# A change to a kernel

A Trainium2 kernel in raw Bass. Each change is traced through the code before it is run; then its result is given, and at the end why.

## The inputs

From the reference program:

~~~python
kernel_name = 'mk_xattn_ffn_d2_seqx_r4_e6f02d'
~~~

The reference program's inputs, by name, type and shape:

~~~text
x: float32 [64, 128, 512]
ctx_2048: float32 [64, 128, 512]
L0_ffn_w_up: float32 [1024, 512]
L0_ffn_w_down: float32 [512, 1024]
L1_ffn_workspace: float32 [16, 512]
L1_ffn_compete_w: float32 [16, 512]
L1_ffn_compete_b: float32 [16]
L1_ffn_write_w: float32 [512, 512]
L1_ffn_write_b: float32 [512]
L1_ffn_in_proj_w: float32 [1536, 512]
L1_ffn_in_proj_b: float32 [1536]
L1_ffn_out_proj_w: float32 [512, 512]
L1_ffn_out_proj_b: float32 [512]
L1_ffn_ig_w: float32 [1, 512]
L1_ffn_ig_b: float32 [1]
L1_ffn_norm_pre_w: float32 [512]
L1_ffn_norm_post_w: float32 [512]
~~~

## The kernel

This version passes the check below. Parts that the changes do not touch are left out, as marked.

~~~python
from contextlib import ExitStack
import concourse.bass as bass
from concourse import mybir
F32 = mybir.dt.float32
BF16 = mybir.dt.bfloat16
ALU = mybir.AluOpType
ACT = mybir.ActivationFunctionType
AX = mybir.AxisListType
def at_least(eng, sem, count):
    if isinstance(count, int) and count <= 0:
        return
    assert isinstance(count, int) or count.min_val >= 1
    eng.wait_ge(sem, count)
class Held:
    def __init__(self, eng, passed):
        self.eng, self.passed = eng, passed
    def wait_ge(self, sem, count):
        self.eng.wait_ge(sem, count)
        if not isinstance(count, int):
            self.eng.sem_inc(self.passed, 1)
# ... lines 21 to 30 left out
class Step:
    GROUPS, SLOTS = 128, 3
    def __init__(self, turn, k):
        self.turn, self.k = turn, k
    def exists(self, ahead):
        return not isinstance(self.turn, int) or 0 <= self.k + ahead < self.GROUPS
    def group(self, ahead):
        return self.turn * 6 + (self.k + ahead)
    def batch(self, ahead):
        return self.turn * 3 + (self.k + ahead) // 2
    def half(self, ahead):
        return (self.k + ahead) % 2
    def slot(self, ahead):
        return (self.k + ahead) // 2 % self.SLOTS
    def lap(self, ahead):
# ... lines 46 to 59 stand in the diff
    def __init__(self, nc, st, w_upT, w_downT, heads_out, recips, hadamard):
        def sb(name, shape, dt):
            return st.enter_context(nc.sbuf_tensor("w_" + name, shape, dt))
        sem = Semaphores(nc, "w_", st)
        KU, KD = w_upT.shape[0] // 128, w_downT.shape[0] // 128
        NU, ND = w_upT.shape[1], w_downT.shape[1]
        assert KU * NU == KD * ND
# ... lines 67 to 74 left out
        self.identf, self.identb = sb("identf", [128, 128], F32), sb("identb", [128, 128], BF16)
# ... lines 76 to 83 left out
def attention0(nc, x, ctx, ctxT, ident, heads_out, ffn):
    B, C, M = x.shape
    D = 16
    H = C // D
    G = 4
    GROUPS = B * H // G
    NT = M // 128
    KROW = 6 * D
    KALL = KROW + 2
    EPS = 1e-5
    NB = Step.SLOTS
    SCALE = float(D) ** -0.5
    assert GROUPS == Step.GROUPS
    with ExitStack() as st:
        def sb(name, shape, dt):
            return st.enter_context(nc.sbuf_tensor("a_" + name, shape, dt))
        def ps(name, shape, dt):
            return st.enter_context(nc.psum_tensor("a_" + name, shape, dt))
        sem = Semaphores(nc, "a_", st)
# ... lines 103 to 114 left out
        V = [sb(f"V{i}", [128, NT, H, 32], F32) for i in range(NB)]
# ... lines 116 to 120 left out
        identf, identb, had = ffn.identf, ffn.identb, ffn.had
# ... lines 122 to 134 left out
        w_step_done, w_floor_done, w_root_done, w_coef_done = map(sem, ("w_step_done", "w_floor_done", "w_root_done", "w_coef_done"))
# ... lines 136 to 151 left out
        SCORES, TURN = G * NT, 4
# ... lines 153 to 160 left out
        def wait_ring(pe, s, use):
            back, before = (0, use - 3) if use >= 3 else (1, use - 3 + SCORES + 1)
            if before == TURN:
                if s.exists(1 - back):
                    pe.wait_ge(max_rows_done, s.group(1 - back) + 1)
            elif s.exists(-back):
                pe.wait_ge(exp_done, s.group(-back) * SCORES + (before if before < TURN else before - 1) + 1)
        @block.sync
        def _(sp):
# ... lines 170 to 174 left out
            def step(s):
# ... lines 176 to 193 left out
                if s.k == -7:
                    sp.dma_start(identf[:, :], ident).then_inc(ident_loaded, 16)
                    sp.dma_start(had[:, 0:128], ffn.hadamard).then_inc(ident_loaded, 16)
                if s.half(4) == 0 and s.exists(4):
# ... lines 198 to 201 left out
                    at_least(held, scores_filled, (b - (NB - 1)) * (2 * SCORES))
                    if s.k != -4:
                        for n, part in enumerate((0, 0, 1, 1, 0, 2)):
# ... lines 205 to 211 stand in the diff
            sp.wait_ge(q_split_done, B)
            sp.wait_ge(k_split_done, B)
            sp.wait_ge(v_done, B)
# ... lines 215 to 225 left out
        def _(pool):
            pool.memset(neg_half[:, :], -0.5).then_inc(preset, 1)
            pool.wait_ge(preset, 1)
            pool.memset(V[0][:, :, :, D:2 * D], 1.0).then_inc(preset, 1)
# ... lines 230 to 232 left out
            def step(s):
                if s.half(6) == 0 and s.exists(6):
# ... lines 235 to 239 left out
                    link(1, pool.tensor_scalar(var_eps[:, :], mean_var[:, i, 1:2], 1.0, EPS, ALU.mult, ALU.add))
# ... lines 241 to 245 left out
                if s.half(6) == 0 and s.exists(6) and s.k != -6:
# ... lines 247 to 250 left out
                    link(4, pool.tensor_scalar(q[:, 0, :], z[:, :], 1.0, 0.0, ALU.mult, ALU.add))
                    link(5, pool.tensor_tensor(rest[:, 0, :], z[:, :], q[:, 0, :], ALU.subtract))
                    link(6, pool.tensor_scalar(q[:, 1, :], rest[:, 0, :], 1.0, 0.0, ALU.mult, ALU.add))
                    pool.tensor_tensor(q[:, 2, :], rest[:, 0, :], q[:, 1, :], ALU.subtract).then_inc(q_split_done, 1)
                    held.wait_ge(q_split_done, b + 1)
                if s.half(5) == 0 and s.exists(5):
# ... lines 257 to 263 left out
                    link(7, pool.tensor_scalar(k[:, 0, :], c_in[i][:, :], 1.0, 0.0, ALU.mult, ALU.add))
                    link(8, pool.tensor_tensor(rest[:, 1, :], c_in[i][:, :], k[:, 0, :], ALU.subtract))
                    link(9, pool.tensor_scalar(k[:, 1, :], rest[:, 1, :], 1.0, 0.0, ALU.mult, ALU.add))
                    pool.tensor_tensor(k[:, 2, :], rest[:, 1, :], k[:, 1, :], ALU.subtract).then_inc(k_split_done, 1)
                    held.wait_ge(k_split_done, b + 1)
                if s.k == -3:
                    for i in range(1, NB):
                        pool.memset(K[i][KROW:KALL, :, :], 1.0).then_inc(preset, 1)
                        pool.wait_ge(preset, 1 + 2 * i)
                        pool.memset(V[i][:, :, :, D:2 * D], 1.0).then_inc(preset, 1)
                        pool.wait_ge(preset, 2 + 2 * i)
                if s.half(3) == 0 and s.exists(3):
                    b, i = s.batch(3), s.slot(3)
                    held.wait_ge(cT_loaded[i], s.lap(3) * 16 + 16)
# ... lines 278 to 284 stand in the diff
            pool.tensor_tensor(w_root[:, :], w_scale[:, 1:2], w_half[:, :], ALU.pow).then_inc(w_root_done, 1)
        @block.vector
        def _(dve):
            held = Held(dve, dve_passed)
            def step(s):
# ... lines 290 to 322 left out
                if s.k == -5:
                    dve.memset(K[0][KROW:KALL, :, :], 1.0).then_inc(first_ones, 1)
                    dve.wait_ge(ident_loaded, 32)
                    dve.tensor_copy(identb[:, :], identf[:, :]).then_inc(ident_ready, 1)
# ... lines 327 to 329 left out
                if 118 <= s.k:
                    j = s.k - 118
                    dve.wait_ge(w_loaded[j % 4], j // 4 * 16 + 16)
                    dve.tensor_reduce(w_sums[:, j // 4, j % 4:j % 4 + 1], w_in[:, j % 4, :], AX.X, ALU.add,
                                      apply_absolute_value=True).then_inc(w_sums_done, 1)
                if 119 <= s.k < 119 + FIRST:
# ... lines 336 to 342 stand in the diff
            dve.tensor_scalar(w_scale[:, :], w_total[:, :], 1.0 / (128 * ffn.N), 1e-5, ALU.mult, ALU.max).then_inc(w_scale_done, 1)
            dve.wait_ge(w_scale_done, 1)
            dve.reciprocal(w_inv[:, :], w_scale[:, :]).then_inc(w_inv_done, 1)
            dve.wait_ge(w_inv_done, 1)
            for j in range(8):
# ... lines 348 to 350 left out
                dve.tensor_scalar(w_in[:, c, :], w_in[:, c, :], w_inv[:, i:i + 1], ROUND, ALU.mult, ALU.add).then_inc(w_rounded, 1)
# ... lines 352 to 365 left out
        def _(pe):
            def step(s):
                for k in range(SCORES):
# ... lines 369 to 403 left out
                    if s.exists(-1) and k % NT == NT - 1:
# ... lines 405 to 407 left out
                            pe.wait_ge(v_done, s.batch(-1) + 1)
                            at_least(pe, out_copied, g)
                        for j in range(G):
# ... lines 411 to 417 stand in the diff
                for k in range(SCORES):
                    if s.exists(0):
                        g, p = s.group(0), s.half(0)
# ... lines 421 to 424 left out
                    if s.exists(-2) and k == 1:
# ... lines 426 to 428 left out
                        act.activation(out_sb[:, p, :], pv_ps[:, :], ACT.Copy).then_inc(out_copied, 1)
# ... lines 430 to 433 left out
                    if s.exists(1) and k == TURN - 1:
# ... lines 435 to 437 left out
                        act.activation(max_rows[:, p, :], turned(s), ACT.Copy).then_inc(max_rows_done, 1)
# ... lines 439 to 441 left out
                        for t in range(2):
                            act.dma_start(Q[i][KROW + t:KROW + t + 1, p * G:(p + 1) * G, :],
                                          max_rows[t * G * NT:(t + 1) * G * NT, p, :]).then_inc(max_rows_in_Q[p], 16)
# ... lines 445 to 451 stand in the diff
    def exists(self, back):
        return not isinstance(self.turn, int) or 0 <= self.k - back < self.n
    def batch(self, back):
        return self.turn * 8 + (self.k - back)
    def slot(self, back, slots):
        return (self.k - back) % slots
# ... lines 458 to 471 stand in the diff
    CK = C // 128
    up, down, coef = ffn.up, ffn.down, ffn.coef
# ... lines 474 to 478 left out
    identf, identb, had = ffn.identf, ffn.identb, ffn.had
    sums, recip = ffn.sums, ffn.recip
    sums_loaded, recips_stored, recip_done = ffn.sums_loaded, ffn.recips_stored, ffn.recip_done
    with ExitStack() as st:
        def sb(name, shape, dt):
            return st.enter_context(nc.sbuf_tensor("b_" + name, shape, dt))
        sem = Semaphores(nc, "b_", st)
        x_in, o_in, r_in = (first + [sb(n, [128, C], F32)] for first, n in zip(ffn.rows_in, ("x_in3", "o_in3", "r_in3")))
# ... lines 487 to 505 left out
        def ps(name, shape, dt):
            return st.enter_context(nc.psum_tensor("b_" + name, shape, dt))
        zT_ps, t1_ps = ps("zT_ps", [128, CK, 128], F32), ps("t1_ps", [128, C], F32)
        qT_ps, hT_ps = ps("qT_ps", [128, IK, 128], BF16), ps("hT_ps", [128, IK, 128], F32)
        t2_ps, out_ps = ps("t2_ps", [128, I], F32), ps("out_ps", [128, C], F32)
# ... lines 511 to 519 left out
        (shift_done, rnd2_done, q2_done, q2T_filled, q2T_done, out_filled, x2_done, pool_passed, dve_passed, sp_passed) = map(
            sem, ("shift_done", "rnd2_done", "q2_done", "q2T_filled", "q2T_done", "out_filled", "x2_done", "pool_passed", "dve_passed", "sp_passed"))
        block = st.enter_context(nc.Block())
        @block.sync
        def _(sp):
# ... lines 525 to 540 left out
            def step(t):
# ... lines 542 to 555 left out
        def _(pool):
# ... lines 557 to 559 left out
            def step(t):
                if t.exists(2):
                    b, j = t.batch(2), t.slot(2, 8)
                    held.wait_ge(moments_done, b + 1)
                    pool.tensor_scalar(var_eps[:, j:j + 1], mean_var[:, j, 1:2], 1.0, EPS, ALU.mult, ALU.add).then_inc(eps_done, 1)
                if t.exists(2):
# ... lines 566 to 569 left out
                    pool.tensor_scalar(shift[:, j:j + 1], mean_var[:, j, 0:1], rstd[:, j:j + 1], -1.0, ALU.mult, ALU.mult).then_inc(shift_done, 1)
# ... lines 571 to 576 left out
                if t.exists(2):
# ... lines 578 to 582 left out
                    pool.tensor_tensor(zo[:, :, 0], zi[:, :, 0], zi[:, :, 1], ALU.add).then_inc(za_done, 1)
                    pool.tensor_tensor(zo[:, :, 1], zi[:, :, 0], zi[:, :, 1], ALU.subtract).then_inc(za_done, 1)
                if t.exists(2):
# ... lines 586 to 589 left out
                    pool.tensor_tensor(zb[:, i, 0:h], za[:, 0:h], za[:, h:C], ALU.add).then_inc(zb_done, 1)
                    pool.tensor_tensor(zb[:, i, h:C], za[:, 0:h], za[:, h:C], ALU.subtract).then_inc(zb_done, 1)
                if t.exists(0):
# ... lines 593 to 596 left out
                    pool.tensor_tensor(x1[:, j, :], x_in[i][:, :], scaled[:, :], ALU.add).then_inc(x1_done, 1)
            pipeline(pool, B, 3, step, lead=10)
        @block.vector
        def _(dve):
# ... lines 601 to 606 left out
            def step(t):
# ... lines 608 to 612 left out
                if t.exists(3):
# ... lines 614 to 619 left out
                    dve.tensor_tensor(w[:, :, 0], v, s[:, :, 1], ALU.add).then_inc(ua_done, 1)
# ... lines 621 to 650 left out
                if t.exists(3):
# ... lines 652 to 655 left out
                    dve.tensor_tensor(u[i][:, 0:h].rearrange("p k d -> p (k d)"), ua[:, 0:I // 2], ua[:, I // 2:I], ALU.add).then_inc(u_done, 1)
# ... lines 657 to 671 left out
                if t.exists(6):
# ... lines 673 to 676 left out
                    dve.scalar_tensor_tensor(x2[:, i, :], out_ps[:, :], out_mul[:, j:j + 1], x1[:, j, :], ALU.mult, ALU.add).then_inc(x2_done, 1)
# ... lines 678 to 689 left out
        def _(pe):
            def step(t):
# ... lines 692 to 719 left out
                if t.exists(6):
                    b, i = t.batch(6), t.slot(6, 2)
                    pe.wait_ge(q2_done, b + 1)
                    pe.wait_ge(q1T_done, min(b + 4, B) if isinstance(b, int) else b + 4)
# ... lines 724 to 744 left out
        def _(act):
            def step(t):
                if t.exists(2):
# ... lines 748 to 750 left out
                    act.activation(q1[:, i, :], rnd1[:, :], ACT.Copy, bias=-ROUND).then_inc(q1_done, 1)
                if t.exists(4):
# ... lines 753 to 755 left out
                    act.activation(rnd2[:, i, :], t2_ps[:, :], ACT.Copy, scale=mul2[:, j:j + 1], bias=ROUND).then_inc(rnd2_done, 1)
# ... lines 757 to 760 left out
                if t.exists(4):
# ... lines 762 to 764 left out
                    act.activation(out_mul[:, j:j + 1], v2[:, j:j + 1], ACT.Copy, scale=kd[:, j:j + 1]).then_inc(out_mul_done, 1)
                if t.exists(0):
                    b, i, j = t.batch(0), t.slot(0, 2), t.slot(0, 8)
                    act.wait_ge(shift_done, b + 1)
# ... lines 769 to 779 left out
                if t.exists(4):
# ... lines 781 to 783 left out
                    act.activation(q2[:, i, :], rnd2[:, i, :], ACT.Copy, bias=-ROUND).then_inc(q2_done, 1)
# ... lines 785 to 792 left out
                if t.exists(1):
# ... lines 794 to 796 left out
                    act.activation(rnd1[:, :], t1_ps[:, :], ACT.Copy, scale=mul1[:, j:j + 1], bias=ROUND).then_inc(rnd1_done, 1)
                if t.exists(0):
# ... lines 799 to 801 left out
                    act.activation(zT[i][:, :, :], zT_ps[:, :, :], ACT.Copy).then_inc(zT_done, 1)
            pipeline(act, B, 5, step, lead=10)
class WorkspaceState:
    def __init__(self, nc, st, x, ident, workspace, compete_wT, compete_b, write_wT, write_b, wq, wkT, wvT, in_proj_cols,
                 out_wT, out_b, pre_cols, norm_post):
        def sb(name, shape, dt=F32):
            return st.enter_context(nc.sbuf_tensor("d_" + name, shape, dt))
        sem = Semaphores(nc, "d0_", st)
        C = x.shape[2]
        S, CK, NB = 16, C // 128, 8
        self.x = x
        self.identf = sb("identf", [128, 128])
# ... lines 814 to 837 left out
        self.z_part_done, self.z_square_done, self.x_ms_done, self.x_r_done = map(
            sem, ("z_part_done", "z_square_done", "x_ms_done", "x_r_done"))
        self.small = [(self.identf[:, :], ident), (self.cw_in[:, :, :], compete_wT.rearrange("(c p) s -> p c s", p=128)),
# ... lines 841 to 851 left out
def causal_attention(nc, x, ctx, ctxT, ident, after, causal_cols, x_out, w):
    B, T, C = x.shape
    H, D = 16, 32
    G = 128 // D
    CK = C // 128
    SCALE = float(D) ** -0.5
    EPS, NEXT_EPS = 1e-5, 1e-6
    with ExitStack() as st:
        def sb(name, shape, dt):
            return st.enter_context(nc.sbuf_tensor("c_" + name, shape, dt))
        def ps(name, shape, dt):
            return st.enter_context(nc.psum_tensor("c_" + name, shape, dt))
        sem = Semaphores(nc, "c_", st)
# ... lines 865 to 870 left out
        V = [sb(f"V{i}", [128, C], F32) for i in range(4)]
        neg_max, bias = sb("neg_max", [128, 2, H], F32), sb("bias", [128, 2, H], F32)
        P = sb("P", [128, 2, H, 128], F32)
        sums = sb("sums", [128, 4, H], F32)
# ... lines 875 to 880 stand in the diff
        after_sb, far = sb("after_sb", [128, 128], F32), sb("far", [128, 128], F32)
        farb = sb("farb", [128, 128], BF16)
# ... lines 883 to 889 stand in the diff
        v_loaded = [sem(f"v_loaded{i}") for i in range(4)]
        x3_stored = [sem(f"x3_stored{i}") for i in range(2)]
        preset, stats_done, moments_done, eps_done, rstd_done, z_done = map(
# ... lines 893 to 900 stand in the diff
        block = st.enter_context(nc.Block())
        @block.sync
        def _(sp):
            sp.dma_start(identf[:, :], ident).then_inc(const_in, 16)
# ... lines 905 to 908 left out
            def step(t):
                if t.exists(0):
# ... lines 911 to 915 left out
                    at_least(held, s_filled, (b - 1) * CK)
                    for h in range(G):
                        sp.dma_start(KD[i][h * D:(h + 1) * D, :, h % 2, :],
# ... lines 919 to 925 stand in the diff
                    held.wait_ge(x3_done, b + 1)
                    sp.dma_start(x_out[b], x3[:, i, :]).then_inc(x3_stored[i], 16)
                if 48 <= t.k < 53:
# ... lines 929 to 938 left out
            pipeline(sp, B, 5, step, ahead=16)
# ... lines 940 to 942 left out
        def _(pool):
# ... lines 944 to 949 left out
            def step(t):
                if t.exists(4):
                    b, i, j = t.batch(4), t.slot(4, 2), t.slot(4, 4)
                    held.wait_ge(o_sum_done, b + 1)
                    pool.tensor_tensor(o_norm[:, :].rearrange("p (h d) -> p h d", d=D), o_sum[:, i].rearrange("p (h d) -> p h d", d=D),
                                       recip[:, j].unsqueeze(2).to_broadcast([128, H, D]), ALU.mult).then_inc(o_norm_done, 1)
                    held.wait_ge(o_norm_done, b + 1)
                    at_least(held, x3_stored[i], t.lap(4, 2) * 16)
                    pool.tensor_tensor(x3[:, i, :], o_norm[:, :], x_in[:, t.slot(4, 8), :], ALU.add).then_inc(x3_done, 1)
                    held.wait_ge(x3_done, b + 1)
                if t.exists(0):
                    b, i = t.batch(0), t.slot(0, 2)
                    held.wait_ge(moments_done, b + 1)
                    pool.tensor_scalar(var_eps[:, :], mean_var[:, i, 1:2], 1.0, EPS, ALU.mult, ALU.add).then_inc(eps_done, 1)
# ... lines 964 to 973 left out
                if t.k == 64:
                    pool.wait_ge(w.moments_done, 8)
                    pool.tensor_scalar(w.var_eps[:, :], w.moments[:, :, 1], 1.0, EPS, ALU.mult, ALU.add).then_inc(w.eps_done, 1)
# ... lines 977 to 983 left out
                    pool.tensor_scalar(w.x_ms[:, :], w.z_square[:, :], 1.0, NEXT_EPS, ALU.mult, ALU.add).then_inc(w.x_ms_done, 1)
# ... lines 985 to 987 left out
            pipeline(pool, B, 5, step, ahead=8)
        @block.vector
        def _(dve):
            dve.wait_ge(const_in, 48)
            dve.tensor_copy(identb[:, :], identf[:, :]).then_inc(const_ready, 1)
            dve.wait_ge(far_turned, 1)
            dve.tensor_scalar(farb[:, :], bank_a[:, 0, :], -2.0 ** 120, None, ALU.mult).then_inc(const_ready, 1)
            held = Held(dve, dve_passed)
            def step(t):
                for c in range(CK):
# ... lines 998 to 1007 left out
                    if t.exists(4) and c == 0:
                        b, i, j = t.batch(4), t.slot(4, 2), t.slot(4, 4)
                        dve.wait_ge(masked_done, b + 1)
                        dve.scalar_tensor_tensor(total[:, j, :], masked[:, j, :], cols[:, 2:3], sums[:, j, :], ALU.mult, ALU.add).then_inc(total_done, 1)
                        dve.wait_ge(total_done, b + 1)
                        at_least(dve, o_norm_done, b - 3)
                        dve.reciprocal(recip[:, j, :], total[:, j, :]).then_inc(recip_done, 1)
                        dve.wait_ge(recip_done, b + 1)
# ... lines 1016 to 1022 stand in the diff
                        dve.tensor_copy(PT[i][:, c * G:(c + 1) * G, :], pT_ps[0][:, :, :]).then_inc(pT_even_done, 1)
                    if t.exists(3) and c == 1:
                        b, j = t.batch(3), t.slot(3, 4)
                        dve.wait_ge(masked_done, b + 1)
                        dve.wait_ge(mv_filled, b + 1)
                        at_least(dve, o_sum_done, b)
                        dve.tensor_tensor(masked_v[:, :].rearrange("p (h d) -> p h d", d=D), bank_a[:, :, :].rearrange("p c (g d) -> p (c g) d", d=D),
                                          masked[:, j].unsqueeze(2).to_broadcast([128, H, D]), ALU.mult).then_inc(masked_v_done, 1)
# ... lines 1031 to 1038 left out
                if t.k == 57:
# ... lines 1040 to 1042 left out
                    dve.tensor_tensor(w.ws_first[:, :], w.ws_in[:, :], w.write_b_row[:, :], ALU.add).then_inc(w.const_ready, 1)
# ... lines 1044 to 1070 left out
            pipeline(dve, B, 5, step, ahead=8)
        @block.tensor
        def _(pe):
            pe.wait_ge(const_in, 48)
            pe.transpose(bank_a[:, 0, :], after_sb[:, :], identf[:, :]).then_inc(far_turned, 1)
            pe.wait_ge(const_ready, 2)
            def step(t):
                for c in range(CK):
# ... lines 1079 to 1093 left out
                    if t.exists(3):
                        b, i = t.batch(3), t.slot(3, 2)
                        pe.wait_ge(exp_done, b * H + (c + 1) * G)
                        at_least(pe, (pT_even_done, pT_odd_done)[c % 2], b * 2 + c // 2)
                        for g in range(G):
                            last = pe.transpose(pT_ps[c % 2][:, g, :], P[:, i, c * G + g, :], identf[:, :])
# ... lines 1100 to 1105 stand in the diff
                        pe.wait_ge(qT_done, min(b + 2, B) if isinstance(b, int) else b + 2)
                        pe.matmul(bank_a[:, :, :], after_sb[:, :], V[t.slot(3, 4)][:, :], start=True, stop=True).then_inc(mv_filled, 1)
                    if t.exists(1) and c == 2:
# ... lines 1109 to 1111 left out
                        for k in range(CK):
                            last = pe.transpose(bank_a[:, k, :], z[:, i, k * 128:(k + 1) * 128], identf[:, :])
                        last.then_inc(qT_filled, 1)
            def products(t, back, c):
                b, i = t.batch(back), t.slot(back, 2)
                if c == 0:
                    at_least(pe, o_sum_done, b)
# ... lines 1119 to 1128 stand in the diff
            act.wait_ge(const_in, 48)
            def step(t):
                for c in range(CK):
                    if t.exists(3) and c % 2 == 1:
                        b, i = t.batch(3), t.slot(3, 2)
                        act.wait_ge(pT_filled, b * CK + c + 1)
                        act.activation(PT[i][:, c * G:(c + 1) * G, :], pT_ps[1][:, :, :], ACT.Copy).then_inc(pT_odd_done, 1)
                    if t.exists(1) and c == 2:
# ... lines 1137 to 1139 left out
                        act.activation(qT[i][:, :, :], bank_a[:, :, :], ACT.Copy).then_inc(qT_done, 1)
                    if t.exists(2):
                        b, i = t.batch(2), t.slot(2, 2)
                        act.wait_ge(bias_done, b * CK + c + 1)
                        if c == 0:
# ... lines 1145 to 1156 stand in the diff
    def __init__(self, q, k, back):
        self.q, self.k = q, k - back
    def exists(self):
        return not isinstance(self.q, int) or 0 <= self.k < self.UNITS
    def n(self):
        return self.q * 4 + self.k
    def pair(self):
        return self.k % 2
    def second(self):
        return self.k % 4 >= 2
    def turn(self):
        return self.q + self.k // 4
# ... lines 1169 to 1180 stand in the diff
    S, K, H = 16, 4, 8
    D = C // H
    CK = C // 128
    NB = 8
    EPS, NORM_EPS = 1e-6, 1e-5
    SCALE = float(D) ** -0.5
    FAR = 3.0e38
    with ExitStack() as st:
        def sb(name, shape, dt=F32):
            return st.enter_context(nc.sbuf_tensor("d_" + name, shape, dt))
        def ps(name, shape, dt=F32):
            return st.enter_context(nc.psum_tensor("d_" + name, shape, dt))
        sem = Semaphores(nc, "d_", st)
        identf, cw_in, cw, pre_col, cb_col, bias_cols = w.identf, w.cw_in, w.cw, w.pre_col, w.cb_col, w.bias_cols
# ... lines 1195 to 1245 left out
        (sc_filled, sc_done, sc_max_done, sc_sub_done, sc_exp_done, sc_sum_done, sc_inv_done, att_done, attT_filled, attT_done) = map(
            sem, ("sc_filled", "sc_done", "sc_max_done", "sc_sub_done", "sc_exp_done", "sc_sum_done", "sc_inv_done", "att_done",
                  "attT_filled", "attT_done"))
        (vo_filled, vo_done, xb_filled, y_done, y_sq_done, y_ms_done, y_r_done, final_done) = map(
# ... lines 1250 to 1257 left out
        assert len(USES) % 3 == 0
# ... lines 1259 to 1267 left out
        def _(sp):
# ... lines 1269 to 1272 left out
            def step(f, u, after):
                if u.exists() and u.second():
                    i = u.pair()
                    def load_first(b):
                        held.wait_ge(out_stored[b % 4], u.eight() * 32 + (b // 4 * 16 + 16))
                        sp.dma_start(x_first[:, b % 4, :], x[u.eight() * NB + b]).then_inc(x_first_loaded[b % 4], 16)
                    def store(b):
                        held.wait_ge(out_ready, u.eight() * NB + (b + 3))
                        sp.dma_start(x_out[u.eight() * NB + b], x_first[:, b % 4, :]).then_inc(out_stored[b % 4], 16)
# ... lines 1282 to 1288 stand in the diff
                            store(b - 1)
                        if 3 <= b < NB - 1:
                            load_first(b + 1)
                    store(NB - 1)
            units(sp, step)
# ... lines 1294 to 1296 left out
        def _(pool):
            held = Held(pool, pool_passed)
            def rms(sq, ms, r, ms_done, r_done, count, cols):
                pool.tensor_scalar(ms, sq, 1.0 / C, EPS, ALU.mult, ALU.add).then_inc(ms_done, 1)
# ... lines 1301 to 1303 left out
            def step(f, u, after):
                if f.exists() and not f.second() and f.k != 0:
                    e = f.eight()
                    held.wait_ge(moments_done, e * NB + NB)
                    pool.tensor_scalar(var_eps[:, :], moments[:, :, 1], 1.0, NORM_EPS, ALU.mult, ALU.add).then_inc(eps_done, 1)
# ... lines 1309 to 1319 left out
                    pool.tensor_scalar(x_ms[:, :], z_square[:, :], 1.0, EPS, ALU.mult, ALU.add).then_inc(x_ms_done, 1)
# ... lines 1321 to 1323 left out
                if f.exists() and f.second():
                    n = f.n()
                    held.wait_ge(x_sq_done, f.eight() * NB + NB)
# ... lines 1327 to 1336 left out
                for b in range(NB):
# ... lines 1338 to 1343 left out
                    if f.exists() and b == 6:
                        n = f.n()
                        held.wait_ge(ws_done, n + 1)
                        pool.tensor_tensor(ws_base[f.pair()][:, :], ws[f.pair()][:, :], write_b_row[:, :], ALU.add).then_inc(ws_base_done, 1)
# ... lines 1348 to 1352 left out
            def add_first(u, b):
                m = u.eight() * NB + b
                held.wait_ge(final_done, u.n() * NB + (b + 1))
                held.wait_ge(x_first_loaded[b % 4], (u.eight() * 2 + (b // 4 + 1)) * 16)
                pool.tensor_tensor(x_first[:, b % 4, :], out_sb[:, b % 2, :], x_first[:, b % 4, :], ALU.add).then_inc(out_ready, 1)
# ... lines 1358 to 1368 left out
        def _(dve):
            held = Held(dve, dve_passed)
            LINKS = 6
            def moments_of(f, half):
                e = f.eight()
                dve.wait_ge(x_loaded[f.pair()][half], f.turn() * 64 + 64)
# ... lines 1375 to 1382 left out
            def step(f, u, after):
# ... lines 1384 to 1386 left out
                def softmax(half):
# ... lines 1388 to 1392 left out
                    dve.tensor_tensor(sc[:, half, :], SC[half][:, :], s_bias[:, half * 4:half * 4 + 4].rearrange("p b c s -> p (b c s)"),
                                      ALU.add).then_inc(sc_done, 1)
# ... lines 1395 to 1398 left out
                def softmax_sum(half):
                    n = u.n()
                    dve.wait_ge(sc_exp_done, n * 2 + (half + 1))
                    dve.tensor_reduce(sc_sum[:, half, :], sc_exp[:, half].rearrange("p (h s) -> p h s", s=S), AX.X, ALU.add).then_inc(sc_sum_done, 1)
# ... lines 1403 to 1405 left out
                def residual(b):
# ... lines 1407 to 1409 left out
                    dve.tensor_tensor(y[:, b % 2, :], xb_ps[b % 2][:, :], X[u.pair()][:, b, :], ALU.add).then_inc(y_done, 1)
                def final(b):
                    m = u.n() * NB + b
                    dve.wait_ge(y_r_done, m + 1)
                    if u.second():
                        dve.wait_ge(out_ready, u.eight() * NB + (b + 1))
# ... lines 1416 to 1419 left out
                def normalise(batches):
                    dve.wait_ge(rstd_done, f.eight() + 1)
# ... lines 1422 to 1424 left out
                first = f.exists() and not f.second() and f.k != 0
# ... lines 1426 to 1445 left out
                if f.exists():
                    n = f.n()
                    held.wait_ge(lg_filled, n + 1)
                    dve.tensor_scalar(lg[:, 0:128], F[U_LG % 3][:, 0:128], cb_col[:, :], None, ALU.add).then_inc(lg_done, 1)
# ... lines 1450 to 1485 left out
                if f.exists():
# ... lines 1487 to 1492 left out
                    dve.tensor_tensor(ws_sum[:, :], F[U_WR % 3][:, :], base[:, :], ALU.add).then_inc(ws_sum_done, 1)
# ... lines 1494 to 1508 left out
                if f.exists():
# ... lines 1510 to 1512 left out
                    dve.tensor_tensor(kd[:, :, :, :], F[U_K % 3][:, :].rearrange("p (c b s) -> p c b s", c=CK, s=S),
                                      bias_cols[:, 1].unsqueeze(2).unsqueeze(3).to_broadcast([128, CK, NB, S]), ALU.add).then_inc(kd_done, 1)
# ... lines 1515 to 1518 left out
                if f.exists():
                    dve.wait_ge(kv_filled, n * 2 + 2)
                    at_least(dve, vo_filled, (n - 1) * NB)
                    for h in range(2):
                        r = slice(h * D, (h + 1) * D)
                        dve.tensor_tensor(vd[f.pair()][r, :, :, h, :], F[U_V % 3][r, :].rearrange("p (c b s) -> p c b s", c=CK, s=S),
                                          bias_cols[r, 2].unsqueeze(2).unsqueeze(3).to_broadcast([D, CK, NB, S]), ALU.add).then_inc(vd_done, 1)
# ... lines 1526 to 1529 left out
        def _(pe):
            pe.wait_ge(const_ready, 10)
            def step(f, u, after):
# ... lines 1533 to 1570 left out
                if f.exists():
# ... lines 1572 to 1574 left out
                    for b in range(NB):
                        if not f.second():
                            pe.wait_ge(z_done, f.eight() * NB + (b + 1))
# ... lines 1578 to 1602 left out
                if f.exists():
                    ft = bank(pe, f, U_LG)
                    pe.wait_ge(lr_done, n + 1)
                    pe.transpose(ft[:, 0:128], lr[:, :, :].rearrange("p b s -> p (b s)"), identf[:, :]).then_inc(lg_filled, 1)
# ... lines 1607 to 1612 left out
                if f.exists():
                    ft = bank(pe, f, U_WT)
                    pe.wait_ge(w_top_done, n * 2 + 2)
                    pe.transpose(ft[:, 0:128], w_top[:, :], identf[:, :]).then_inc(wT_filled, 1)
# ... lines 1617 to 1684 left out
        def _(act):
            act.wait_ge(small_in, 16 * (7 + 2 * NB))
            def step(f, u, after):
                def values(b):
# ... lines 1689 to 1691 left out
                    act.activation(VO[b % 2][:, :], vo_ps[:, :], ACT.Copy).then_inc(vo_done, 1)
# ... lines 1693 to 1698 left out
                def copy_att(half):
                    act.wait_ge(attT_filled, u.n() * 2 + (half + 1))
                    at_least(act, xb_filled, (u.n() - 1) * NB + (half * 4 + 4))
                    act.activation(attT[half][:, :, :], SC[half][:, :].rearrange("p (b t) -> p b t", b=4), ACT.Copy).then_inc(attT_done, 1)
# ... lines 1703 to 1710 left out
                if f.exists():
                    n, i = f.n(), f.pair()
                    for b in range(NB):
# ... lines 1714 to 1716 left out
                        act.activation(XT[i][:, :, b, :], F[(U_XT + b) % 3][:, :].rearrange("p (c t) -> p c t", c=CK), ACT.Copy).then_inc(xT_done, 1)
# ... lines 1718 to 1729 left out
                if f.exists():
                    act.wait_ge(lt_filled, n + 1)
                    at_least(act, l_filled, n)
                    act.activation(lt[:, :], F[U_LT % 3][:, 0:256], ACT.Copy).then_inc(lt_done, 1)
# ... lines 1734 to 1747 left out
                if f.exists():
                    for half in range(2):
                        act.wait_ge(g_filled, n * 2 + (half + 1))
                        at_least(act, gT_filled, (n - 1) * 2 + (half + 1))
                        act.activation(g[:, half, :], F[(U_G + half) % 3][:, :], ACT.Copy).then_inc(g_done, 1)
# ... lines 1753 to 1757 left out
                if f.exists():
# ... lines 1759 to 1761 left out
                    if f.second():
                        act.wait_ge(x_sq_done, f.eight() * NB + NB)
# ... lines 1764 to 1768 left out
                if f.exists():
                    act.wait_ge(wsT_filled, n + 1)
                    at_least(act, kv_filled, n * 2)
                    act.activation(wsT[:, :, :], F[U_WST % 3][:, :].rearrange("p (c r) -> p c r", c=CK), ACT.Copy).then_inc(wsT_done, 1)
# ... lines 1773 to 1775 left out
                if f.exists():
                    act.wait_ge(bias_filled, n * 2 + 2)
                    at_least(act, sc_done, n * 2)
                    for h in range(2):
                        act.activation(s_bias[:, :, :, h * S:(h + 1) * S].rearrange("p b c s -> p c b s"),
                                       (vo_ps, xb_ps[0])[h][:, :].rearrange("p (c b s) -> p c b s", c=CK, b=NB), ACT.Copy).then_inc(bias_done, 1)
                    for c in range(CK):
# ... lines 1783 to 1785 left out
                        for h in range(2):
                            act.activation(A[:, c, :, :, h * S:(h + 1) * S].rearrange("p b c s -> p c b s"),
                                           (F[(U_A + c - 1 + h) % 3] if c % 2 else SC[h])[:, :].rearrange("p (c b s) -> p c b s", c=CK, b=NB), ACT.Copy).then_inc(a_done, 1)
            units(act, step)
def decoder(nc, x, ctx, ctxT, ident, hadamard, after, causal_cols, w_upT, w_downT, workspace, compete_wT, compete_b,
            write_wT, write_b, wq, wkT, wvT, in_proj_cols, out_wT, out_b, pre_cols, norm_post, out):
    B, T, C = x.shape
# ... lines 1793 to 1805 left out
def kernel(**inputs):
# ... lines 1807 to 1812 left out
    B, T, C = x.shape
# ... lines 1814 to 1842 left out
~~~

## The check

Each version is built for the chip and then run in the instruction-level simulator with its race detector on. The run must end, and the outputs must be finite and agree with the reference within bounds. A version can fail by a data race, a semaphore race, a deadlock, NaN or inf, wrong values, a read of memory that it has not written, or a refusal by the build. The simulator fills memory that was never written with NaN and refuses most reads of bytes that still belong to an earlier tile.

## Change 1, to the kernel above

~~~diff
--- before.py
+++ after.py
@@ -46,14 +46,8 @@
         return self.turn + (self.k + ahead) // 6
     def pair(self, ahead):
         return self.turn * 3 + (self.k + ahead) // 2
-def run_steps(eng, first, loop_from, loop_to, last, body):
-    assert (loop_to - loop_from) % 6 == 0
-    for k in range(first, loop_from):
-        body(Step(0, k))
-    with eng.Fori(0, (loop_to - loop_from) // 6) as turn:
-        for k in range(6):
-            body(Step(turn, loop_from + k))
-    for k in range(loop_to, last + 1):
+def run_steps(eng, first, last, body):
+    for k in range(first, last + 1):
         body(Step(0, k))
 ROUND = 1.5 * 2.0 ** 23
 class FfnState:
@@ -205,7 +199,7 @@
                             sp.dma_start(Q[i][n * D:(n + 1) * D, :, :], q_split[:, i, part, :]).then_inc(Q_loaded[i], 16)
                     for n, part in enumerate((0, 1, 0, 1, 2, 0)):
                         sp.dma_start(K[i][n * D:(n + 1) * D, :, :], k_split[:, i, part, :]).then_inc(K_loaded[i], 16)
-            run_steps(sp, -8, 2, 116, 126, step)
+            run_steps(sp, -8, 126, step)
             for b in range(FIRST):
                 sp.wait_ge(ffn.recip_done, b + 1)
                 sp.dma_start(ffn.recips[b], ffn.recip[:, b, :]).then_inc(ffn.recips_stored[b], 16)
@@ -278,7 +272,7 @@
                     at_least(held, pv_done, (b - (NB - 1)) * (2 * NT))
                     pool.tensor_scalar(V[i][:, :, :, 0:D], cT_in[i][:, :].rearrange("p (t h d) -> p t h d", t=NT, d=D), 1.0, 0.0,
                                        ALU.mult, ALU.add).then_inc(v_done, 1)
-            run_steps(pool, -6, 4, 118, 126, step)
+            run_steps(pool, -6, 126, step)
             pool.memset(w_half[:, :], 0.5).then_inc(preset, 1)
             pool.wait_ge(preset, 1 + 2 * NB)
             pool.wait_ge(w_scale_done, 1)
@@ -336,7 +330,7 @@
                     b = s.k - 119
                     dve.wait_ge(ffn.sums_loaded[b], 16)
                     dve.reciprocal(ffn.recip[:, b, :], ffn.sums[:, b, :]).then_inc(ffn.recip_done, 1)
-            run_steps(dve, -7, 1, 115, 125, step)
+            run_steps(dve, -7, 125, step)
             dve.wait_ge(w_total_filled, 1)
             dve.tensor_reduce(w_total[:, :], max_ps[0][:, 0, 0:8].rearrange("p (i j) -> p i j", i=2), AX.X, ALU.add).then_inc(w_total_done, 1)
             dve.wait_ge(w_total_done, 1)
@@ -411,7 +405,7 @@
                             last = pe.matmul(pv_ps[32 * j:32 * j + 32, :], V[i][:, t, p * G + j, :], P[p][j][:, t, :],
                                              start=(t == 0), stop=(t == NT - 1))
                         last.then_inc(pv_done, 1)
-            run_steps(pe, -2, 2, 122, 128, step)
+            run_steps(pe, -2, 128, step)
         @block.scalar
         def _(act):
             def step(s):
@@ -445,7 +439,7 @@
             act.wait_ge(q_split_done, 1)
             for n, part in enumerate((0, 0, 1, 1, 0, 2)):
                 act.dma_start(Q[0][n * D:(n + 1) * D, :, :], q_split[:, 0, part, :]).then_inc(Q_loaded[0], 16)
-            run_steps(act, -1, 4, 124, 129, step)
+            run_steps(act, -1, 129, step)
 class At:
     def __init__(self, turn, k, n):
         self.turn, self.k, self.n = turn, k, n
@@ -458,14 +452,7 @@
     def lap(self, back, slots):
         return self.turn * (8 // slots) + (self.k - back) // slots
 def pipeline(eng, n, depth, body, lead=8, ahead=0):
-    assert n % 8 == 0 and depth <= lead + 1
-    turns = (n - ahead - lead) // 8
-    for k in range(lead):
-        body(At(0, k, n))
-    with eng.Fori(0, turns) as turn:
-        for k in range(lead, lead + 8):
-            body(At(turn, k, n))
-    for k in range(lead + 8 * turns, n + depth):
+    for k in range(n + depth):
         body(At(0, k, n))
 def ternary_ffn(nc, x, ffn, x_out):
     B, T, C = x.shape
@@ -875,6 +862,7 @@
         masked = sb("masked", [128, 4, H], F32)
         total, recip = sb("total", [128, 4, H], F32), sb("recip", [128, 4, H], F32)
         PT = [sb(f"PT{i}", [128, H, 128], F32) for i in range(2)]
+        oT = sb("oT", [128, 2, CK, 128], F32)
         masked_v, o_sum, o_norm = sb("masked_v", [128, C], F32), sb("o_sum", [128, 2, C], F32), sb("o_norm", [128, C], F32)
         x3 = sb("x3", [128, 2, C], F32)
         identf, identb = sb("identf", [128, 128], F32), sb("identb", [128, 128], BF16)
@@ -883,7 +871,7 @@
         cols = sb("cols", [128, 3], F32)
         s_ps = ps("s_ps", [128, 2, 2, 512], F32)
         pT_ps = [ps(f"pT_ps{i}", [128, G, 128], F32) for i in range(2)]
-        bank_a, bank_b = ps("bank_a", [128, CK, 128], F32), ps("bank_b", [128, C], F32)
+        bank_a, bank_b = ps("bank_a", [128, CK, 128], F32), ps("bank_b", [128, CK, 128], F32)
         const_in, const_ready, far_turned = sem("const_in"), sem("const_ready"), sem("far_turned")
         x_loaded = [sem(f"x_loaded{i}") for i in range(2)]
         k_loaded = [sem(f"k_loaded{i}") for i in range(2)]
@@ -893,8 +881,8 @@
             sem, ("preset", "stats_done", "moments_done", "eps_done", "rstd_done", "z_done"))
         qT_filled, qT_done, s_filled, max_done, bias_done, exp_done, masked_done = map(
             sem, ("qT_filled", "qT_done", "s_filled", "max_done", "bias_done", "exp_done", "masked_done"))
-        pT_filled, pT_even_done, pT_odd_done, o_filled, mv_filled, shift_done = map(
-            sem, ("pT_filled", "pT_even_done", "pT_odd_done", "o_filled", "mv_filled", "shift_done"))
+        pT_filled, pT_even_done, pT_odd_done, oT_filled, oT_done, o_filled, mv_filled = map(
+            sem, ("pT_filled", "pT_even_done", "pT_odd_done", "oT_filled", "oT_done", "o_filled", "mv_filled"))
         total_done, recip_done, masked_v_done, o_sum_done, o_norm_done, x3_done = map(
             sem, ("total_done", "recip_done", "masked_v_done", "o_sum_done", "o_norm_done", "x3_done"))
         sp_passed, pool_passed, dve_passed = map(sem, ("sp_passed", "pool_passed", "dve_passed"))
@@ -919,7 +907,7 @@
                                      ctxT[b].rearrange("(c r) k -> r c k", r=128)[h * D:(h + 1) * D]).then_inc(k_loaded[i], 16)
                 if t.exists(1):
                     b, i = t.batch(1), t.slot(1, 4)
-                    at_least(held, o_filled, b - 3)
+                    at_least(held, oT_filled, b - 3)
                     sp.dma_start(V[i][:, :], ctx[b]).then_inc(v_loaded[i], 16)
                 if t.exists(4):
                     b, i = t.batch(4), t.slot(4, 2)
@@ -1016,7 +1004,7 @@
                         dve.wait_ge(o_filled, b + 1)
                         dve.wait_ge(masked_v_done, b + 1)
                         at_least(dve, o_norm_done, b - 1)
-                        dve.tensor_tensor(o_sum[:, i, :], bank_b[:, :], masked_v[:, :], ALU.add).then_inc(o_sum_done, 1)
+                        dve.tensor_tensor(o_sum[:, i, :], bank_b[:, :, :].rearrange("p c d -> p (c d)"), masked_v[:, :], ALU.add).then_inc(o_sum_done, 1)
                     if t.exists(3) and c % 2 == 0:
                         b, i = t.batch(3), t.slot(3, 2)
                         dve.wait_ge(pT_filled, b * CK + c + 1)
@@ -1100,6 +1088,12 @@
                         last.then_inc(pT_filled, 1)
                         if c > 0:
                             products(t, 3, c - 1)
+                    if t.exists(4) and c == 0:
+                        b, i = t.batch(4), t.slot(4, 2)
+                        pe.wait_ge(oT_done, b + 1)
+                        for k in range(CK):
+                            last = pe.transpose(bank_b[:, k, :], oT[:, i, k, :], identf[:, :])
+                        last.then_inc(o_filled, 1)
                     if t.exists(3) and c == 0:
                         b = t.batch(3)
                         pe.wait_ge(v_loaded[t.slot(3, 4)], t.lap(3, 4) * 16 + 16)
@@ -1119,10 +1113,10 @@
                 pe.wait_ge((pT_even_done, pT_odd_done)[c % 2], b * 2 + c // 2 + 1)
                 for g in range(G):
                     h = c * G + g
-                    last = pe.matmul(bank_b[:, h * D:(h + 1) * D], PT[i][:, h, :], V[t.slot(back, 4)][:, h * D:(h + 1) * D],
+                    last = pe.matmul(bank_b[g * D:(g + 1) * D, c, :], V[t.slot(back, 4)][:, h * D:(h + 1) * D], PT[i][:, h, :],
                                      start=True, stop=True)
                 if c == CK - 1:
-                    last.then_inc(o_filled, 1)
+                    last.then_inc(oT_filled, 1)
             pipeline(pe, B, 5, step)
         @block.scalar
         def _(act):
@@ -1145,12 +1139,21 @@
                             at_least(act, pT_filled, (b - 1) * CK)
                             at_least(act, total_done, b - 3)
                         for g in range(G):
+                            if g == 2 and c == CK - 1 and t.exists(3):
+                                turn_out(t)
                             h = c * G + g
                             act.activation(P[:, i, h, :], s_ps[:, c % 2, g // 2, g % 2 * 128:g % 2 * 128 + 128], ACT.Exp, scale=SCALE, bias=bias[:, i, h:h + 1],
                                            accum_out=sums[:, t.slot(2, 4), h:h + 1]).then_inc(exp_done, 1)
                         if c == CK - 1:
                             at_least(act, masked_v_done, b - 3)
                             act.activation(masked[:, t.slot(2, 4), :], bias[:, i, :], ACT.Exp, bias=cols[:, 1:2]).then_inc(masked_done, 1)
+                if t.exists(3) and not t.exists(2):
+                    turn_out(t)
+            def turn_out(t):
+                b, i = t.batch(3), t.slot(3, 2)
+                act.wait_ge(oT_filled, b + 1)
+                at_least(act, o_filled, b - 1)
+                act.activation(oT[:, i], bank_b[:, :, :], ACT.Copy).then_inc(oT_done, 1)
             pipeline(act, B, 5, step)
 class Unit:
     UNITS = 16
@@ -1169,12 +1172,7 @@
     def eight(self):
         return self.turn() * 2 + self.pair()
 def units(eng, body):
-    for k in range(2):
-        body(Unit(0, k, 0), Unit(0, k, 1), Unit(0, k, -1))
-    with eng.Fori(0, 3) as q:
-        for k in range(2, 6):
-            body(Unit(q, k, 0), Unit(q, k, 1), Unit(q, k, -1))
-    for k in range(14, 17):
+    for k in range(Unit.UNITS + 1):
         body(Unit(0, k, 0), Unit(0, k, 1), Unit(0, k, -1))
 def workspace_ffn(nc, x, w, x_out):
     B, T, C = x.shape
@@ -1282,7 +1280,7 @@
                     for b in range(4):
                         load_first(b)
                     for b in range(NB):
-                        if not isinstance(u.q, int):
+                        if u.eight() < 6:
                             held.wait_ge(y_done, u.n() * NB + (b + 1))
                             sp.dma_start(X[i][:, b, :], x[(u.eight() + 2) * NB + b]).then_inc(x_loaded[i][b // 4], 16)
                         if b >= 1:
~~~

### Trace

1. The hunks in order.
 - `run_steps` loses its hardware loop, and five call sites lose two arguments.
 - `pipeline` loses its loop; `lead` and `ahead` stay as unused parameters.
 - `oT` is new, `[128, 2, CK, 128]` F32, 4096 bytes a partition.
 - `bank_b` becomes `[128, CK, 128]` F32, still 2 KiB, one bank.
 - Semaphore `shift_done` goes; `oT_filled` and `oT_done` come.
 - The V load waits on `oT_filled`.
 - DVE reads `bank_b` flattened.
 - PE transposes `oT` into `bank_b` and then raises `o_filled`.
 - `products` swaps its operands and raises `oT_filled`.
 - ACT gets `turn_out`.
 - `units` loses its loop.
 - The refill test becomes `u.eight() < 6`.

2. `run_steps`. Old sp: -8..1, then 19 turns of k=2..7 (groups of steps 2..115), then 116..126. New: -8..126, the same steps. Old dve: -7..0, 1..114, 115..125. Pool 4..117, pe 2..121 and act 4..123 also close without a gap. `group` was `turn*6 + k + ahead` and is now `k + ahead`. The slot has period 6 in k, so it is the same. Do the special steps fire twice? `118 <= s.k` gives j=0..7 once, and `s.k == -3`, `-5` and `-7` occur once. This closes.

3. `pipeline`. With B=64 (from 8 eights in 16 units), lead 8: 0..7, 7 turns for 8..63, tail 64..68. For causal sp (`ahead=16`) the old loop ended at 47 and the tail began at 48, so `48 <= t.k < 53` ran once, as it does in `range(69)`. `t.k == 64` and `t.k == 57` were in the tails from 56 and stay single. `batch`, `slot` and `lap` with turn 0 give the same numbers, since 8 is a multiple of every slot count. `min(b + 2, B)` now applies everywhere and bites only near the end.

4. `Held` with integer counts only waits and never raises `passed`. Does anything wait on `passed`? No printed line does, and the prologue steps ran this way before.

5. `units`. Old k: 0, 1, then 2..13, then 14..16. New: 0..16. The loop had u.k = 1..4 per q; `second()` held for 2 and 3, so the eights refilled were 0..5. The new test: u.k=2,3 gives 0,1; u.k=10,11 gives 4,5; u.k=14,15 gives 6,7, with no refill. The highest index is `x[(5+2)*8+7]` = `x[63]`, in bounds. `f.k != 0` excludes only unit 0, as before.

6. New matmul: `pe.matmul(bank_b[g*D:(g+1)*D, c, :], V[...][:, h*D:(h+1)*D], PT[i][:, h, :])`. The stationary operand is 128 x 32 and the moving one 128 x 128, both F32. The Trainium skill's TensorE page gives lhsT.T @ rhs, so the output is [32, 128] = sum over keys of V[key,d] PT[key,query], which is the head's output turned. Output starts are partitions 0, 32, 64 and 96, legal column tiles. Does `start=True` on c=1 spoil c=0? It clears bits and not data in that quadrant, and nothing accumulates later. This closes.

7. Layout. `oT[g*32+d, i, c, q]` transposed gives `bank_b[q, c, g*32+d]`, flat column c*128+g*32+d = h*D+d with h=c*4+g. That is the layout of `masked_v`. The transposes are F32 128 x 128 with `identf`. All 128 partitions and four c of `bank_b` are written by 16 products before the ACT read. `oT[:, i]` is written whole.

8. `bank_b` order for batch b. PE's last product raises `oT_filled` to b+1. ACT waits for b+1, reads, and raises `oT_done` to b+1. PE waits for that before `transpose(bank_b...)` and raises `o_filled` to b+1. DVE waits for it, reads, and raises `o_sum_done` to b+1. PE's `products` c=0 of batch b+1 has `at_least(pe, o_sum_done, b+1)`. So no two engines meet in the bank. Raising only on the last matmul suffices, because MATMULs complete in program order by the TensorE page.

9. `oT` slot reuse: batch b writes slot b%2 after `at_least(act, o_filled, b-1)`, so batch b-2's transposes have completed. For b=2 this needs 1, the end of batch 0. Closed.

10. V slots: batch b overwrites batch b-4; `oT_filled >= b-3` means that products of batch b-4 are finished, and its earlier `mv` matmul too. PT slots: batch b's copies wait on `pT_filled`, whose transposes come in PE order after batch b-2's products. Closed.

11. Deadlock question. ACT in step k, c=3, g=2, waits for `oT_filled` of batch k-3. `products(t, 3, c - 1)` covers c=0..2. The call for c=3 is in left-out lines; the `back` parameter and `t.batch(4)` in the new transposes fit a call at step k+1, c=0. That product needs `pT_odd_done` of c=3, which ACT did at the head of c=3. PE's pT transposes there for batch k-2 need 4 exps, and ACT has done 14. The `mv` wait in step k+1 asks `qT_done` = k, which is batch k-1, done by ACT at step k, c=2.

12. What remains is the score matmul in step k+1, c=0, in left-out lines. It writes `s_ps[:, 0]`, last read by ACT's exps at c=2 of batch k-2. Those 12 exps precede `turn_out`. If that wait asked for all 16, ACT and PE would block; the double buffer `c % 2` requires only 12. The exact line is not visible, so this is a residual risk.

13. DVE in step k+1, c=0, waits `o_filled` for batch k-3. PE raises it in the same c=0, after transposes that need `pT_even_done` of the previous batch, done in DVE step k, c=2. DVE's copy of the new even tile follows without a cycle. `mv` comes after the new transposes in PE, and its DVE reader is at c=1. No cycle. The new PE wait on `oT_done` is met by ACT's step k, which needs only the earlier product.

14. Ends. k=2: `exists(3)` is false, so there is no `turn_out`. k=3: batch 0, PE raises it in step 4. k=65: batch 62 inside the exps. k=66: `exists(2)` is false, and the trailing `if` handles batch 63, whose product and transposes come in PE step 67 and whose DVE read is in DVE step 67. All 64 batches are turned once. `turn_out` is defined after `step` but before `pipeline` calls it.

15. Names: `shift_done` in the causal part has no printed user; the FFN has its own. 4096 bytes of growth cannot be set against a total. PSUM in the causal part is 4+2+1+1 = 8 banks, unchanged. One more semaphore is small.

16. Weighing: the unrolling reproduces the same steps, and the turned product is right in layout and ordered at each hand-over. The riskiest access is PE's transpose into `bank_b` while ACT may read it, closed by `pe.wait_ge(oT_done, b + 1)`. The unseen score wait and total space leave some doubt. The forecast is a pass.

Verdict before the run: it passes the check (chance of passing: 82 in 100).

### Result

The version passed the check. It also gave the right result on a Trainium2 chip.

## Why change 1 passed

A near version deadlocked:

~~~text
DeadlockException: Deadlock detected!
simulate(): machine quiescent with 8 timeline(s) still parked — deadlock:
  Core 0: DVE is stuck at I-48913 (EventSemaphore, just before kernel.py:1377): d0_x_loaded0_0 (Sem104) is 64 and must be >= 128. Everything found on this core that adds to it has run; SP I-35715 (DMACopy, kernel.py:926) is the last in program order.
  Core 0: PL is stuck at I-47331 (TensorScalarPtr, kernel.py:1306): d0_moments_done (Sem109) is 16 and must be >= 24. DVE I-48919 (BNStatsAggregate, kernel.py:1380) would add 1, but comes 5 instructions after I-48913, where DVE is stuck; 47 more instructions would add to it.
[cut]
~~~

From that version to this one:

~~~diff
--- before.py
+++ after.py
@@ -1281,5 +1281,5 @@
                         load_first(b)
                     for b in range(NB):
-                        if not isinstance(u.q, int):
+                        if u.eight() < 6:
                             held.wait_ge(y_done, u.n() * NB + (b + 1))
                             sp.dma_start(X[i][:, b, :], x[(u.eight() + 2) * NB + b]).then_inc(x_loaded[i][b // 4], 16)
~~~

The easiest place to break is the X refill in `workspace_ffn`. The old `units` loop gave `u.q` a loop register for `u.k` = 1..4, so `not isinstance(u.q, int)` selected `second()` units of eights 0 to 5. Unrolled, every `u.q` is the integer 0, so the old guard would never be true. `if u.eight() < 6:` restores the selection: `u.k` = 2, 3, 6, 7, 10, 11 give eights 0 to 5, which load eights 2 to 7, up to `x[63]`.

The near version kept the old guard. Each refill adds 4 x 16 = 64 to each half's `x_loaded`. DVE waits for `f.turn() * 64 + 64`, which is 128 at turn 1, and the message shows `x_loaded0_0` at 64 with nothing left that adds to it. Pool is stuck behind it: `e * NB + NB` is 24 for eight 2, while `moments_done` is 16, the eights 0 and 1. The rule comes from the code and the message: a wait is met only if enough increments are issued.

The turned product also holds: `pe.wait_ge(oT_done, b + 1)` keeps the transposes out of `bank_b` until ACT has read it, and `at_least(pe, o_sum_done, b)` keeps the next products out until DVE has read it.

The trace in hindsight. Step 5 decided it: it listed the units that the old loop refilled, eights 0..5, and matched them to the new test. It did not count `x_loaded`, nor say that the old guard would be dead after unrolling; with 64 per refill per half, the wait for 128 is met. Steps 8 to 14 recount correctly, including 14 exps before `turn_out` and batch 63 turned at k=66. Steps 4, 11 and 12 rested on left-out lines: users of `passed`, the call of `products` for c=3, and the score wait. The pass settles that none of these blocks in the simulator, and also that the 4096-byte `oT` of step 15 fits; the chip run gave the right result.

To carry over. When a hardware loop is unrolled in Python, check every guard that tests whether the loop index is an int, since it becomes constant, and count the increments it governs against the largest wait.
